# A change to a kernel

A Trainium2 kernel in Tile. Each change is traced through the code before it is run; then its result is given, and at the end why.

## The inputs

The reference program's inputs, by name, type and shape:

~~~text
L0_attn_x: float32 [4, 512, 256]
L0_attn_Wqk: float32 [256, 256]
L0_attn_bqk: float32 [256]
L0_attn_Wv: float32 [256, 256]
L0_attn_bv: float32 [256]
L0_attn_Wu: float32 [256, 256]
L0_attn_bu: float32 [256]
L0_attn_Wo: float32 [256, 256]
L0_attn_bo: float32 [256]
L0_attn_ln_g: float32 [256]
L0_attn_ln_b: float32 [256]
L0_ffn_gate_kernel: float32 [256, 8]
L0_ffn_w0_kernel: float32 [8, 256, 512]
L0_ffn_w1_kernel: float32 [8, 256, 512]
L0_ffn_wo_kernel: float32 [8, 512, 256]
~~~

## The kernel

This version passes the check below.

~~~python
import math
from contextlib import ExitStack
import concourse.bass as bass
import concourse.tile as tile
from concourse import mybir
from concourse._compat import with_exitstack
from concourse.masks import make_identity
F32 = mybir.dt.float32
I32 = mybir.dt.int32
U32 = mybir.dt.uint32
AF = mybir.ActivationFunctionType
ALU = mybir.AluOpType
AX = mybir.AxisListType
PSUM = bass.MemoryType.PSUM
ENGINES = (
    mybir.EngineType.PE, mybir.EngineType.Activation, mybir.EngineType.DVE,
    mybir.EngineType.Pool, mybir.EngineType.SP,
)
P = 128
LN_EPS = 1e-5
GUESS = 0.375**0.2
GUESS_BITS = 0x5F3759DF + round(math.log2(GUESS) * 2**23)
HEAD_DIM = 16
BANKS = 8
BANK = 512
HALF = 64
@with_exitstack
def kernel_body(
    ctx: ExitStack,
    tc: tile.TileContext,
    x: bass.AP,
    wqk: bass.AP,
    wv: bass.AP,
    wu: bass.AP,
    wo: bass.AP,
    cols: bass.AP,
    bv: bass.AP,
    bo: bass.AP,
    gate: bass.AP,
    w0: bass.AP,
    w1: bass.AP,
    w2: bass.AP,
    out: bass.AP,
):
    nc = tc.nc
    B, N, E = x.shape
    NE, _, M = w0.shape
    NT = N // P
    EC = E // P
    MC = M // P
    HPC = P // HEAD_DIM
    T = B * N
    TOPK = 2
    LATE = 3
    FULL = T * TOPK // P
    USUAL = FULL - NE // 2
    EARLY = 2 * N * TOPK // P - NE + 1
    SURE = T * TOPK // P - NE + 1
    SECOND = NE // 2
    REG = T + P
    ROW = E + 4
    OW = MC * E
    const = ctx.enter_context(tc.tile_pool(name="const", bufs=1))
    xpool = ctx.enter_context(tc.tile_pool(name="x", bufs=B))
    carry = ctx.enter_context(tc.tile_pool(name="carry", bufs=2))
    work = ctx.enter_context(tc.tile_pool(name="work", bufs=2))
    small = ctx.enter_context(tc.tile_pool(name="small", bufs=2))
    blk = ctx.enter_context(tc.tile_pool(name="blk", bufs=4))
    dram = ctx.enter_context(tc.tile_pool(name="dram", bufs=1, space=bass.MemoryType.DRAM))
    psum = ctx.enter_context(tc.tile_pool(name="psum", bufs=1, space=PSUM))
    banks = psum.tile([P, BANKS, BANK], F32, name="banks")
    used = [0]
    def bank(shape, name, n=1):
        at = (used[0] + used[0] % n) % BANKS
        used[0] = (at + n) % BANKS
        if n == 2:
            return banks[:, at : at + 2, 0 : shape[2]]
        tile_ = banks[:, at, 0 : math.prod(shape[1:])]
        if len(shape) == 3:
            tile_ = tile_.rearrange("p (a b) -> p a b", a=shape[1])
        return tile_
    SLOT = NT * E
    AT = {"kT": 0, "tok": 3, "feat": 9, "uT": 12, "kv": 15}
    COUNT = {"kT": 3, "tok": 6, "feat": 3, "uT": 3, "kv": 3}
    arena = const.tile([P, 16, SLOT], F32, name="arena")
    turns = dict.fromkeys(AT, 0)
    def att(tag):
        i = turns[tag] % COUNT[tag]
        turns[tag] += 1
        if tag == "kv":
            return arena[:, AT[tag], bass.ts(i, E)]
        return arena[:, AT[tag] + i, :]
    xg = dram.tile([NE * REG + P, ROW], F32, name="xg")
    whole = out.rearrange("b n e -> (b n) e")
    def load(name, src, more=0):
        p, *dims, n = src.shape
        t = const.tile([p, *dims, n + more], F32, tag=name, name=name)
        nc.sync.dma_start(out=t[:, :, 0:n] if more else t, in_=src)
        return t
    def load_x(b):
        t = xpool.tile([P, NT, E + NE], F32, tag="x", name=f"x_{b}")
        n = NT // 2 if b == 0 else NT
        for i in range(0, NT, n):
            nc.sync.dma_start(
                out=t[:, i : i + n, 0:E], in_=x[b].rearrange("(t p) e -> p t e", p=P)[:, i : i + n, :]
            )
        return t
    xs = [load_x(0)]
    wqk_sb = load("wqk", wqk.rearrange("(c p) h -> p c h", p=P))
    cols_sb = load("cols", cols)
    wv_sb = load("wv", wv.rearrange("(c p) h -> p c h", p=P), NE)
    nc.sync.dma_start(out=wv_sb[:, :, E:], in_=gate.rearrange("(c p) e -> p c e", p=P))
    xs.append(load_x(1))
    bv_sb = load("bv", bv.partition_broadcast(P))
    wu_sb = load("wu", wu.rearrange("(c p) h -> p c h", p=P))
    xs.append(load_x(2))
    bo_sb = load("bo", bo.partition_broadcast(P))
    bo_col = load("bo_col", bo.rearrange("(c p) -> p c", p=P))
    wo_sb = load("wo", wo.rearrange("(c p) h -> p c h", p=P), NE)
    for b in range(3, B):
        xs.append(load_x(b))
    hw_sb = [const.tile([P, NE * OW], F32, name=f"w{i}_sb") for i in range(2)]
    for e in range(NE):
        for i, src in enumerate((w0, w1)):
            nc.sync.dma_start(
                out=hw_sb[i][:, bass.ts(e, OW)].rearrange("p (c m) -> p c m", c=EC),
                in_=src[e].rearrange("(c p) m -> p c m", p=P),
            )
    w2_sb = arena[:, 0:NE, :].rearrange("p e w -> p (e w)")
    hidden_w2 = [*hw_sb, w2_sb]
    staging = [arena[:, 12 + i, :] for i in range(4)]
    more_staging = [arena[:, 9 + i, :] for i in range(7)]
    def load_w2():
        for e in range(NE):
            nc.sync.dma_start(
                out=arena[:, e, :].rearrange("p (c d) -> p c d", c=MC),
                in_=w2[e].rearrange("(c p) d -> p c d", p=P),
            )
    ident = const.tile([P, P], F32)
    make_identity(nc, ident)
    head_mask = const.tile([P, HPC, HEAD_DIM], F32)
    nc.gpsimd.memset(head_mask, 1.0)
    nc.gpsimd.affine_select(
        out=head_mask, in_=head_mask, compare_op=ALU.is_ge, fill=0.0, base=0,
        pattern=[[-HEAD_DIM, HPC], [0, HEAD_DIM]], channel_multiplier=1,
    )
    nc.gpsimd.affine_select(
        out=head_mask, in_=head_mask, compare_op=ALU.is_ge, fill=0.0, base=HEAD_DIM - 1,
        pattern=[[HEAD_DIM, HPC], [0, HEAD_DIM]], channel_multiplier=-1,
    )
    head_mask = head_mask.rearrange("p h d -> p (h d)")
    upto = const.tile([P, NE, NE], F32)
    nc.gpsimd.memset(upto, 1.0)
    nc.gpsimd.affine_select(
        out=upto, in_=upto, compare_op=ALU.is_ge, fill=0.0, base=0,
        pattern=[[1, NE], [-1, NE]], channel_multiplier=0,
    )
    earlier = const.tile([P, P], F32)
    nc.gpsimd.memset(earlier, 1.0)
    nc.gpsimd.affine_select(
        out=earlier, in_=earlier, compare_op=ALU.is_ge, fill=0.0, base=-1,
        pattern=[[1, P]], channel_multiplier=-1,
    )
    gate_sb = const.tile([P, EC, NE], F32, name="gate")
    gate_bo = const.tile([P, EC, NE], F32, name="gate_bo")
    bo_gate = const.tile([P, NE], F32, name="bo_gate")
    ones = const.tile([P, P], F32)
    nc.gpsimd.memset(ones, 1.0)
    def counting(name, shape, pattern, base=0, per_partition=0, dtype=F32):
        t = const.tile(shape, dtype, name=name)
        nc.gpsimd.iota(
            t, pattern=pattern, base=base, channel_multiplier=per_partition,
            allow_small_or_imprecise_dtypes=True,
        )
        return t
    token_i = counting("token", [P, B * NT], [[P, B * NT]], per_partition=1, dtype=I32)
    spare_i = counting("spare", [P, 1], [[0, 1]], per_partition=1, dtype=I32)
    experts = counting("experts", [P, NE], [[1, NE]])
    spread = counting("spread", [P, NE], [[REG // P, NE]])
    region = counting("region", [P, NE], [[REG, NE]])
    ends = counting("ends", [1, NE, T // P], [[0, NE], [P, T // P]], base=P)
    ordinal = counting("ordinal", [1, FULL, NE], [[1, FULL], [0, NE]])
    rows = counting("rows", [1, FULL], [[P, FULL]])
    step = const.tile([1, NE], F32, name="step")
    nc.gpsimd.memset(step, float(NE * REG))
    done = const.tile([1, NE], F32, name="done")
    empty = const.tile([P, ROW], F32, name="empty")
    nc.gpsimd.memset(empty, 0.0)
    nc.gpsimd.tensor_copy(empty[:, E + 1 : E + 2].bitcast(I32), spare_i)
    def apart(ins, b):
        for group in ("writes", "reads"):
            tc.declare_no_dep(ins.ins, group=group, reason="other rows of xg")
        tc.add_to_no_dep_group("writes", ins.ins)
        for known in range(b):
            tc.add_to_no_dep_group(f"after {known}", ins.ins)
    apart(nc.sync.dma_start(out=xg[NE * REG : NE * REG + P, :], in_=empty), 0)
    def layernorm(dst, src, b, which):
        mv = small.tile([P, NT, 2], F32, tag="mv", name=f"mv_{which}_{b}")
        for t in range(NT):
            st = small.tile([P, 6], F32, tag="st", name=f"st_{which}_{b}_{t}")
            nc.vector.bn_stats(out=st, in_=src[:, t, :])
            nc.vector.bn_aggr(out=mv[:, t, :], in_=st)
        var = small.tile([P, NT], F32, tag="var", name=f"var_{which}_{b}")
        nc.vector.tensor_scalar(var, mv[:, :, 1], LN_EPS, None, ALU.add)
        rs = small.tile([P, NT], F32, tag="rs3" if which == "3" else "rs", name=f"rs_{which}_{b}")
        nt = small.tile([P, NT], F32, tag="nt", name=f"nt_{which}_{b}")
        nc.vector.tensor_scalar(nt.bitcast(I32), var.bitcast(I32), 1, None, ALU.arith_shift_right)
        nc.vector.tensor_scalar(
            rs.bitcast(I32), nt.bitcast(I32), -1.0, float(GUESS_BITS), ALU.mult, ALU.add
        )
        nc.vector.tensor_tensor(nt, rs, rs, ALU.mult)
        nc.vector.tensor_tensor(nt, nt, var, ALU.mult)
        nc.vector.scalar_tensor_tensor(nt, nt, -1.25 / GUESS**3, nt, ALU.add, ALU.mult)
        nc.vector.scalar_tensor_tensor(rs, nt, 1.875 / GUESS, rs, ALU.add, ALU.mult)
        nc.vector.tensor_tensor(nt, rs, rs, ALU.mult)
        nc.vector.scalar_tensor_tensor(nt, nt, -0.5, var, ALU.mult, ALU.mult)
        nc.vector.scalar_tensor_tensor(rs, nt, 1.5, rs, ALU.add, ALU.mult)
        nc.vector.scalar_tensor_tensor(nt, mv[:, :, 0], -1.0, rs, ALU.mult, ALU.mult)
        state[which, b] = rs
        if which == "1":
            sd = small.tile([P, NT], F32, tag="sd", name=f"sd_{b}")
            nc.vector.tensor_tensor(sd, var, rs, ALU.mult)
            state["sd", b] = sd
        for t in range(NT):
            if t % 2:
                nc.scalar.activation(
                    dst[:, t, :], src[:, t, :], AF.Identity, bias=nt[:, t : t + 1], scale=rs[:, t : t + 1]
                )
            else:
                nc.vector.tensor_scalar(
                    dst[:, t, :], src[:, t, :], rs[:, t : t + 1], nt[:, t : t + 1], ALU.mult, ALU.add
                )
    def transposed(src, c, name):
        ps = bank([P, N], name)
        for t in range(NT):
            nc.tensor.transpose(ps[:, bass.ts(t, P)], src[:, t, bass.ts(c, P)], ident)
        return ps
    def halves(dst, ps):
        for i in range(0, N, N // 2):
            nc.scalar.copy(dst[:, i : i + N // 2], ps[:, i : i + N // 2])
    def attention(b):
        xb = xs[b]
        xn = att("tok").rearrange("p (t e) -> p t e", t=NT)
        layernorm(xn, xb[:, :, 0:E], b, "1")
        for t in range(NT):
            nc.gpsimd.tensor_tensor(xb[:, t, 0:E], xb[:, t, 0:E], bo_sb, ALU.add)
        yield
        xT = att("feat").rearrange("p (c n) -> p c n", c=EC)
        for c in range(EC):
            halves(xT[:, c, :], transposed(xn, c, f"xTp_{b}_{c}"))
        yield
        kT = att("kT").rearrange("p (c n) -> p c n", c=EC)
        for c in range(EC):
            ps = bank([P, N], f"qp_{b}_{c}")
            for k in range(EC):
                nc.tensor.matmul(
                    ps, lhsT=wqk_sb[:, k, bass.ts(c, P)], rhs=xT[:, k, :],
                    start=(k == 0), stop=(k == EC - 1),
                )
            ex = work.tile([P, N], F32, tag="ex", name=f"ex_{b}_{c}", bufs=4)
            nc.scalar.activation(ex, ps, AF.Exp, bias=cols_sb[:, 0, c : c + 1])
            nc.vector.tensor_scalar(ex, ex, 1.0, -1.0, ALU.min, ALU.add)
            nc.vector.scalar_tensor_tensor(
                kT[:, c, :], ps, cols_sb[:, 0, c : c + 1], ex, ALU.add, ALU.max
            )
        yield
        def project():
            for c in range(EC):
                ps = bank([P, N], f"up_{b}_{c}")
                for k in range(EC):
                    nc.tensor.matmul(
                        ps, lhsT=wu_sb[:, k, bass.ts(c, P)], rhs=xT[:, k, :],
                        start=(k == 0), stop=(k == EC - 1),
                    )
                nc.scalar.activation(uT[:, c, :], ps, AF.Silu, bias=cols_sb[:, 1, c : c + 1])
        v = att("tok").rearrange("p (t e) -> p t e", t=NT)
        for t0 in range(0, NT, 2):
            ps = bank([P, 2, E + NE], f"vp_{b}_{t0}", 2)
            for t in range(t0, t0 + 2):
                for k in range(EC):
                    nc.tensor.matmul(
                        ps[:, t - t0, :], lhsT=xT[:, k, bass.ts(t, P)], rhs=wv_sb[:, k, :],
                        start=(k == 0), stop=(k == EC - 1),
                    )
            vz = work.tile([P, 2, E], F32, tag="ex", name=f"vz_{b}_{t0}", bufs=4)
            nc.vector.tensor_tensor(
                vz, ps[:, :, 0:E], bv_sb.unsqueeze(1).to_broadcast([P, 2, E]), ALU.add
            )
            nc.vector.tensor_tensor(
                xb[:, t0 : t0 + 2, E:], ps[:, :, E:],
                state["sd", b][:, t0 : t0 + 2].unsqueeze(2).to_broadcast([P, 2, NE]), ALU.mult,
            )
            nc.scalar.activation(v[:, t0 : t0 + 2, :], vz, AF.Silu)
        uT = att("uT").rearrange("p (c n) -> p c n", c=EC)
        if b < LATE:
            project()
        if b == 0:
            ps = bank([P, NE], "gate_sum")
            for k in range(EC):
                nc.tensor.matmul(
                    ps, lhsT=ones, rhs=wv_sb[:, k, E:], start=(k == 0), stop=(k == EC - 1)
                )
            nc.vector.scalar_tensor_tensor(
                gate_sb, ps.unsqueeze(1).to_broadcast([P, EC, NE]), -1.0 / E, wv_sb[:, :, E:],
                ALU.mult, ALU.add,
            )
            for k in range(EC):
                nc.gpsimd.tensor_scalar(
                    gate_bo[:, k, :], gate_sb[:, k, :], bo_col[:, k : k + 1], None, ALU.mult
                )
            ps = bank([P, EC, E], "woTp")
            for k in range(EC):
                for c in range(EC):
                    nc.tensor.transpose(ps[:, k, bass.ts(c, P)], wo_sb[:, c, bass.ts(k, P)], ident)
            woT = work.tile([P, EC, E], F32, tag="ex", name="woT", bufs=4)
            nc.scalar.copy(woT, ps)
        yield
        kn = att("tok").rearrange("p (t e) -> p t e", t=NT)
        for t0 in range(0, NT, 2):
            ps = bank([P, 2, E], f"knp_{b}_{t0}")
            for t in range(t0, t0 + 2):
                for c in range(EC):
                    nc.tensor.transpose(
                        ps[:, t - t0, bass.ts(c, P)], kT[:, c, bass.ts(t, P)], ident
                    )
            nc.scalar.copy(kn[:, t0 : t0 + 2, :], ps)
        if b == 0:
            ps = bank([P, EC + 1, NE], "wog")
            for c in range(EC):
                for k in range(EC):
                    nc.tensor.matmul(
                        ps[:, c, :], lhsT=woT[:, k, bass.ts(c, P)], rhs=gate_sb[:, k, :],
                        start=(k == 0), stop=(k == EC - 1),
                    )
            for k in range(EC):
                nc.tensor.matmul(
                    ps[:, EC, :], lhsT=ones, rhs=gate_bo[:, k, :],
                    start=(k == 0), stop=(k == EC - 1),
                )
            nc.scalar.copy(wo_sb[:, :, E:], ps[:, 0:EC, :])
            nc.scalar.copy(bo_gate, ps[:, EC, :])
        yield
        kv = att("kv").rearrange("p (c n) -> p c n", c=EC)
        ps = bank([P, EC, HALF], f"kvp_{b}")
        for c in range(EC):
            for t in range(NT):
                for j in range(0, P, HALF):
                    here = bass.ds(c * P + j, HALF)
                    nc.tensor.matmul(
                        ps[j : j + HALF, c, :], lhsT=kn[:, t, here], rhs=v[:, t, here],
                        start=(t == 0), stop=(t == NT - 1), tile_position=(0, j),
                    )
        nc.gpsimd.tensor_tensor(
            xb[:, :, E:], xb[:, :, E:], bo_gate.unsqueeze(1).to_broadcast([P, NT, NE]), ALU.add
        )
        four = [P, EC, P // HALF, HALF]
        nc.vector.tensor_tensor(
            kv.rearrange("p c (j d) -> p c j d", d=HALF),
            ps.unsqueeze(2).to_broadcast(four),
            head_mask.rearrange("p (j d) -> p j d", d=HALF).unsqueeze(1).to_broadcast(four),
            ALU.mult,
        )
        yield
        o = att("tok").rearrange("p (t e) -> p t e", t=NT)
        for t0 in range(0, NT, 2):
            ps = bank([P, 2, E], f"op_{b}_{t0}")
            for t in range(t0, t0 + 2):
                for c in range(EC):
                    nc.tensor.matmul(
                        ps[:, t - t0, bass.ts(c, P)], lhsT=kT[:, c, bass.ts(t, P)],
                        rhs=kv[:, c, :], start=True, stop=True,
                    )
            nc.scalar.copy(o[:, t0 : t0 + 2, :], ps)
        if b >= LATE:
            project()
        yield
        layernorm(o, o, b, "2")
        yield
        yT = att("feat").rearrange("p (c n) -> p c n", c=EC)
        for c in range(EC):
            nc.scalar.activation(
                yT[:, c, :], transposed(o, c, f"oTp_{b}_{c}"), AF.Identity,
                bias=cols_sb[:, 3, c : c + 1], scale=cols_sb[:, 2, c : c + 1],
            )
            nc.vector.tensor_tensor(yT[:, c, :], yT[:, c, :], uT[:, c, :], ALU.mult)
        yield
        x1 = xb
        for t0 in range(0, NT, 2):
            ps = bank([P, 2, E + NE], f"ap_{b}_{t0}", 2)
            for t in range(t0, t0 + 2):
                for c in range(EC):
                    nc.tensor.matmul(
                        ps[:, t - t0, :], lhsT=yT[:, c, bass.ts(t, P)], rhs=wo_sb[:, c, :],
                        start=(c == 0), stop=(c == EC - 1),
                    )
            nc.vector.tensor_tensor(
                x1[:, t0 : t0 + 2, :], ps, xb[:, t0 : t0 + 2, :], ALU.add
            )
        ins = nc.scalar.dma_start(out=out[b].rearrange("(t p) e -> p t e", p=P), in_=x1[:, :, 0:E])
        tc.declare_no_dep(ins.ins, group="adds", reason="other rows of the output")
        for known in range(b):
            tc.add_to_no_dep_group(f"after {known}", ins.ins)
        yield
        hn = carry.tile([P, NT, TOPK, ROW], F32, tag="hn", name=f"hn_{b}")
        for k in range(TOPK):
            nc.gpsimd.tensor_copy(
                hn[:, :, k, E + 1 : E + 2].bitcast(I32), token_i[:, b * NT : (b + 1) * NT].unsqueeze(2)
            )
            nc.gpsimd.memset(hn[:, :, k, E + 2 : ROW], 0.0)
        mask = small.tile([P, NT + 1, NE], F32, tag="mask", name=f"mask_{b}")
        nc.gpsimd.tensor_copy(mask[:, 0, :], state["count"])
        ps = x1[:, :, E:]
        best = small.tile([P, NT, 8], F32, tag="best", name=f"best_{b}")
        chosen = small.tile([P, NT, 8], U32, tag="chosen", name=f"chosen_{b}")
        for t in range(NT):
            nc.vector.max(best[:, t, :], ps[:, t, :])
            nc.vector.max_index(chosen[:, t, :], best[:, t, :], ps[:, t, :])
        four = [P, NT, TOPK, NE]
        sel = small.tile(four, F32, tag="sel", name=f"sel_{b}")
        nc.vector.tensor_tensor(
            sel, chosen[:, :, 0:TOPK].unsqueeze(3).to_broadcast(four),
            experts.unsqueeze(1).unsqueeze(1).to_broadcast(four), ALU.is_equal,
        )
        nc.vector.tensor_tensor(mask[:, 1:, :], sel[:, :, 0, :], sel[:, :, 1, :], ALU.add)
        layernorm(hn[:, :, 0, 0:E], x1[:, :, 0:E], b, "3")
        for t in range(NT):
            nc.gpsimd.tensor_copy(hn[:, t, 1, 0:E], hn[:, t, 0, 0:E])
        two = small.tile([P, NT], F32, tag="two", name=f"two_{b}")
        nc.vector.tensor_tensor(two, best[:, :, 1], best[:, :, 0], ALU.subtract)
        nc.vector.tensor_tensor(two, two, state["3", b], ALU.mult)
        nc.scalar.activation(two, two, AF.Exp)
        sum_ = small.tile([P, NT], F32, tag="sum", name=f"sum_{b}")
        nc.vector.tensor_scalar(sum_, two, 1.0, None, ALU.add)
        nc.vector.reciprocal(hn[:, :, 0, E], sum_)
        nc.vector.tensor_tensor(hn[:, :, 1, E], hn[:, :, 0, E], two, ALU.mult)
        yield
        pos = bank([P, NT, NE], f"pos_{b}")
        nc.tensor.matmul(pos, lhsT=earlier, rhs=mask[:, 1:, :], start=True, stop=False)
        for d in range(NT):
            nc.tensor.matmul(
                pos[:, d:, :], lhsT=ones, rhs=mask[:, 0 : NT - d, :], start=False, stop=(d == NT - 1)
            )
        at = small.tile(four, F32, tag="at", name=f"at_{b}")
        nc.vector.tensor_tensor(at, sel, pos.unsqueeze(2).to_broadcast(four), ALU.mult)
        idx_i = small.tile([P, NT, TOPK], I32, tag="idx_i", name=f"idx_i_{b}")
        with nc.allow_low_precision("integers below 2^24"):
            nc.vector.tensor_reduce(idx_i, at, AX.X, ALU.add)
        count = small.tile([P, NE], F32, tag="count", name=f"count_{b}")
        nc.vector.tensor_reduce(count, mask.rearrange("p t e -> p e t"), AX.X, ALU.add)
        state["count"] = count
        for t in range(NT):
            if b == B - 1 and t > 0:
                yield
            for k in range(TOPK):
                ins = nc.gpsimd.indirect_dma_start(
                    out=xg[:, :], out_offset=bass.IndirectOffsetOnAxis(ap=idx_i[:, t, k : k + 1], axis=0),
                    in_=hn[:, t, k, :], in_offset=None,
                    bounds_check=NE * REG - 1, oob_is_err=True,
                )
                if b == B - 1:
                    tc.keep_in_program_order(ins)
                apart(ins, b)
    def total():
        tot = bank([P, NE], "tot")
        nc.tensor.matmul(tot, lhsT=ones, rhs=state["count"], start=True, stop=True)
        return tot
    def last_rows(tot):
        end = const.tile([1, NE], I32, name="end")
        nc.vector.tensor_copy(end, tot[0:1, :])
        few = const.tile([1, NE], F32, name="few")
        c = tmp([1, NE], "c", "last")
        nc.vector.tensor_tensor(c, tot[0:1, :], region[0:1], ALU.subtract)
        nc.vector.tensor_scalar(few, c, float(P), None, ALU.is_lt)
        first = const.tile([1, NE], I32, name="first")
        nc.vector.tensor_scalar(
            first, end, P.bit_length() - 1, P.bit_length() - 1,
            ALU.arith_shift_right, ALU.logical_shift_left,
        )
        nc.vector.scalar_tensor_tensor(first, few, float(NE * REG), first, ALU.mult, ALU.max)
        pairs = [
            (f"last_{e}", B - 1, (e, e + 1), [first[:, i : i + 1] for i in (e, e + 1)], None)
            for e in range(0, NE, 2)
        ]
        return pairs, first, end, few
    def pad(end):
        loads, starts = nc.values_load_multi_w_load_instructions(
            end, engines=[mybir.EngineType.SP], min_val=0, max_val=NE * REG,
            skip_runtime_bounds_check_because="a region's start and a count",
        )
        for ins in loads:
            tc.keep_in_program_order(ins)
        for row in starts:
            apart(nc.sync.dma_start(out=xg[bass.ds(row, P), :], in_=empty), B - 1)
    def tmp(shape, what, name):
        return small.tile(shape, F32, tag=what, name=f"{what}_{name}", bufs=1)
    def upto_each(new, name):
        sq = tmp([1, NE, NE], "sq", name)
        nc.vector.tensor_tensor(
            sq, new.unsqueeze(1).to_broadcast([1, NE, NE]), upto[0:1], ALU.mult
        )
        cum = tmp([1, NE], "cum", name)
        nc.vector.tensor_reduce(cum, sq, AX.X, ALU.add)
        return cum
    def listed(cum, base, n, name):
        nc.vector.tensor_tensor(
            step[:, 0 : NE - 1], base[:, 1:NE], base[:, 0 : NE - 1], ALU.subtract
        )
        grid = [1, n, NE]
        behind = tmp(grid, "behind", name)
        nc.vector.tensor_tensor(
            behind, ordinal[:, 0:n, :], cum.unsqueeze(1).to_broadcast(grid), ALU.is_ge
        )
        which = tmp([1, n], "which", name)
        nc.vector.tensor_reduce(which, behind, AX.X, ALU.add)
        nc.vector.tensor_tensor(
            behind, behind, step.unsqueeze(1).to_broadcast(grid), ALU.mult
        )
        first = tmp([1, n], "first", name)
        nc.vector.tensor_reduce(first, behind, AX.X, ALU.add)
        nc.vector.scalar_tensor_tensor(
            first, first, base[:, 0:1], rows[:, 0:n], ALU.add, ALU.add
        )
        table = const.tile([1, 2, n], I32, name=f"table_{name}")
        nc.vector.tensor_scalar(table[:, 0, :], first, float(NE * REG), None, ALU.min)
        nc.vector.tensor_scalar(table[:, 1, :], which, float(NE - 1), float(OW), ALU.min, ALU.mult)
        return table
    def seconds(first, end, few):
        new = tmp([1, NE], "new", "second")
        nc.vector.tensor_tensor(new, end, first, ALU.subtract)
        nc.vector.tensor_scalar(new, new, float(HALF), None, ALU.is_gt)
        cum = upto_each(new, "second")
        base = tmp([1, NE], "base", "second")
        nc.vector.tensor_tensor(base, cum, new, ALU.subtract)
        nc.vector.scalar_tensor_tensor(base, base, -float(P), first, ALU.mult, ALU.add)
        nc.vector.tensor_scalar(base, base, float(HALF), None, ALU.add)
        table = listed(cum, base, NE, "second")
        nc.vector.tensor_scalar(new, cum, float(USUAL - EARLY - SECOND), None, ALU.add)
        nc.vector.tensor_tensor(
            state["found"], state["cum"][:, NE - 1 : NE], new[:, NE - 1 : NE], ALU.max
        )
        nc.vector.tensor_reduce(new[:, 0:1], few, AX.X, ALU.max)
        nc.vector.scalar_tensor_tensor(
            state["found"], new[:, 0:1], float(FULL), state["found"], ALU.mult, ALU.max
        )
        only = const.tile([1, NE], I32, name="only")
        nc.vector.tensor_scalar(few, few, -float(NE * REG), float(NE * REG), ALU.mult, ALU.add)
        nc.vector.tensor_tensor(only, few, region[0:1], ALU.max)
        at = [[table[0:1, i, j : j + 1] for j in range(NE)] for i in range(2)]
        return [
            (f"second_{j}", B - 1, None, at[0][j : j + 2], at[1][j : j + 2])
            for j in range(0, SECOND, 2)
        ], [
            (f"second_{j}", B - 1, None, at[0][j : j + 1], at[1][j : j + 1])
            for j in range(SECOND, NE)
        ], [(f"few_{e}", B - 1, (e,), [only[:, e : e + 1]], None) for e in range(NE)]
    def plan(tot, n, b, name):
        vec = [1, NE]
        c = tmp(vec, "c", name)
        nc.vector.tensor_tensor(c, tot[0:1, :], region[0:1], ALU.subtract)
        full = [1, NE, T // P]
        over = tmp(full, "over", name)
        nc.vector.tensor_tensor(
            over, c.unsqueeze(2).to_broadcast(full), ends, ALU.is_ge
        )
        new = tmp(vec, "new", name)
        nc.vector.tensor_reduce(new, over, AX.X, ALU.add)
        if b == B - 1:
            nc.vector.tensor_tensor(new, new, done, ALU.subtract)
        cum = upto_each(new, name)
        cumex = tmp(vec, "cumex", name)
        nc.vector.tensor_tensor(cumex, cum, new, ALU.subtract)
        base = tmp(vec, "base", name)
        if b == B - 1:
            nc.vector.tensor_tensor(base, done, cumex, ALU.subtract)
            nc.vector.scalar_tensor_tensor(base, base, float(P), region[0:1], ALU.mult, ALU.add)
        else:
            nc.vector.scalar_tensor_tensor(base, cumex, -float(P), region[0:1], ALU.mult, ALU.add)
        table = listed(cum, base, n, name)
        if b == B - 1:
            state["found"] = const.tile([1, 1], I32, name="found")
            state["cum"] = const.tile(vec, F32, name="cum_full")
            nc.vector.tensor_copy(state["cum"], cum)
        else:
            nc.vector.tensor_scalar(done, cumex, -1.0, float(n), ALU.mult, ALU.add)
            nc.vector.scalar_tensor_tensor(done, done, 0.0, new, ALU.max, ALU.min)
        return [
            (f"{name}_{j}", b, None, [table[0:1, 0, j : j + 1]], [table[0:1, 1, j : j + 1]])
            for j in range(n)
        ]
    def read(entry, most, *engines):
        loads, (value,) = nc.values_load_multi_w_load_instructions(
            entry, engines=list(engines), min_val=0, max_val=most,
            skip_runtime_bounds_check_because="plan() keeps it within them",
        )
        for ins in loads:
            tc.keep_in_program_order(ins)
        return value
    def fetch(block):
        j, b, experts, rows, places = block
        g = blk.tile([P, ROW], F32, tag="g", name=f"g_{j}", bufs=8)
        n = P // len(rows)
        for i, row in enumerate(rows):
            row = read(row, NE * REG, mybir.EngineType.SP)
            ins = nc.sync.dma_start(out=g[bass.ts(i, n), :], in_=xg[bass.ds(row, n), :])
            tc.declare_no_dep(ins.ins, group=f"after {b}", reason="rows of batches up to b")
            tc.add_to_no_dep_group("reads", ins.ins)
        return block, g
    def turn(block, g):
        j, b, experts, rows, places = block
        ps = bank([P, EC, P], f"gp_{j}")
        for c in range(EC):
            nc.tensor.transpose(ps[:, c, :], g[:, bass.ts(c, P)], ident)
        gT = arena[:, 8, bass.ts(state["turned"] % 4, E)].rearrange("p (c n) -> p c n", c=EC)
        state["turned"] += 1
        nc.scalar.copy(gT, ps)
        if experts is not None:
            return block, [[(t, e * OW) for t in hidden_w2] for e in experts], g, gT
        own = len(rows) == 1
        at = read(places[-1], (NE - 1) * OW, mybir.EngineType.Activation, mybir.EngineType.DVE)
        spots = staging if b < B - 1 else more_staging
        w = [None] * 3
        for i, copy in enumerate((nc.scalar.copy, nc.vector.tensor_copy, nc.vector.tensor_copy)):
            if i < 2 or not own:
                w[i] = (spots[state["staged"] % len(spots)], 0)
                state["staged"] += 1
                copy(w[i][0], hidden_w2[i][:, bass.ds(at, OW)])
        return block, [w] if own else [[None] * 3, w], g, gT
    def weights(i, block, w):
        return [
            known[i] or (hidden_w2[i], read(block[4][u], (NE - 1) * OW, mybir.EngineType.PE))
            for u, known in enumerate(w)
        ]
    def half(i, block, w, g, gT):
        ps = bank([P, MC, P], f"hp_{block[0]}_{i}")
        w = weights(i, block, w)
        if len(w) == 1:
            (t, at), = w
            for m in range(MC):
                for k in range(EC):
                    nc.tensor.matmul(
                        ps[:, m, :], lhsT=t[:, bass.ds(at + k * M + m * P, P)],
                        rhs=gT[:, k, :], start=(k == 0), stop=(k == EC - 1),
                    )
            return ps
        for k in range(EC):
            for u, (t, at) in enumerate(w):
                here = bass.ts(u, HALF)
                nc.tensor.matmul(
                    ps.rearrange("p m n -> p (m n)")[here, :], lhsT=gT[:, k, here],
                    rhs=t[:, bass.ds(at + k * M, M)], start=(k == 0), stop=(k == EC - 1),
                    tile_position=(0, u * HALF),
                )
        return ps
    def hidden(s, block, w, g, gT):
        ps = half(1, block, w, g, gT)
        it = work.tile([P, MC, P], F32, tag="ex", name=f"it_{block[0]}", bufs=4)
        nc.vector.tensor_tensor(it, s, ps, ALU.mult)
        return block, w, g, it
    def flip(block, w, g, it):
        ps = bank([P, MC, P], f"itp_{block[0]}")
        for m in range(MC):
            nc.tensor.transpose(ps[:, m, :], it[:, m, :], ident)
        it = work.tile([P, MC, P], F32, tag="ex", name=f"itT_{block[0]}", bufs=4)
        nc.scalar.copy(it, ps)
        return block, w, g, it
    def finish(block, w, g, it):
        j, b, experts, rows, places = block
        ps = bank([P, E], f"eo_{j}")
        w = weights(2, block, w)
        for m in range(MC):
            for u, (t, at) in enumerate(w):
                here = bass.ts(u, P // len(w))
                nc.tensor.matmul(
                    ps[here, :], lhsT=it[:, m, here], rhs=t[:, bass.ds(at + m * E, E)],
                    start=(m == 0), stop=(m == MC - 1),
                    tile_position=None if len(w) == 1 else (0, u * HALF),
                )
        if block in rare:
            k = rare.index(block)
            nc.vector.tensor_scalar(state["made"][:, k, :], ps, g[:, E : E + 1], None, ALU.mult)
            nc.vector.tensor_copy(state["whose"][:, k : k + 1], g[:, E + 1 : E + 2].bitcast(I32))
            return
        ys = blk.tile([P, E], F32, tag="ys", name=f"ys_{j}")
        nc.vector.tensor_scalar(ys, ps, g[:, E : E + 1], None, ALU.mult)
        for u in range(len(w)):
            here = bass.ts(u, P // len(w))
            if u:
                ins = nc.gpsimd.tensor_copy(
                    g[0:HALF, E + 1 + u : E + 2 + u].bitcast(I32), g[here, E + 1 : E + 2].bitcast(I32)
                )
                tc.keep_in_program_order(ins)
            ins = nc.gpsimd.indirect_dma_start(
                out=whole[:, :],
                out_offset=bass.IndirectOffsetOnAxis(
                    ap=g[0 : P // len(w), E + 1 + u : E + 2 + u].bitcast(I32), axis=0
                ),
                in_=ys[here, :], in_offset=None,
                bounds_check=T - 1, oob_is_err=True, compute_op=ALU.add,
            )
            if b < B - 1:
                tc.keep_in_program_order(ins)
            tc.declare_no_dep(ins.ins, group=f"after {b}", reason="tokens of batches up to b")
            tc.add_to_no_dep_group("adds", ins.ins)
    fetched, turned, made, rare = [], [], [], []
    def advance(block=None):
        if block is not None:
            fetched.append(fetch(block))
        if fetched and (len(fetched) > 1 or block is None):
            turned.append(turn(*fetched.pop(0)))
        block = turned.pop(0) if turned and (len(turned) > 1 or not fetched) else None
        if block:
            s = work.tile([P, MC, P], F32, tag="s", name=f"s_{block[0][0]}")
            nc.scalar.activation(s, half(0, *block), AF.Silu)
        ready = made.pop(0) if made else None
        two = ready and len(ready[1]) == 2
        if two:
            ready = flip(*ready)
        elif ready:
            finish(*ready)
        if block:
            made.append(hidden(s, *block))
        if two:
            finish(*ready)
    state = {"staged": 0, "turned": 0, "count": spread}
    STAGES = 12
    W2_AT = 9
    begin = [0, 4, 8, 12]
    other = {17: 0, 19: 0, 20: 1, 21: 1}
    running = [attention(b) for b in range(B)]
    ready = []
    for at in range(max(begin) + STAGES + NT - 1):
        for b in reversed(range(B)):
            n = int(begin[b] <= at < begin[b] + STAGES + (NT - 1) * (b == B - 1))
            for _ in range(other.get(at, n) if b == B - 2 else n):
                next(running[b], None)
        if at == begin[B - 1] + W2_AT:
            load_w2()
        if at == begin[1] + STAGES:
            ready += [None] * 3 + plan(total(), EARLY, 1, "early")
        if at == begin[B - 1] + STAGES:
            tot = const.tile([1, NE], F32, name="tot")
            nc.vector.tensor_copy(tot, total()[0:1, :])
            last, first, end, few = last_rows(tot)
        if ready:
            block = ready.pop(0)
            if block:
                advance(block)
    for block in ready:
        advance(block)
    pad(end)
    state["found"] = const.tile([1, 1], I32, name="found")
    blocks = plan(tot, FULL - EARLY, B - 1, "full")
    middle = blocks[SURE - EARLY : USUAL - EARLY]
    for block in last[:2]:
        advance(block)
    pairs, alone, small_ones = seconds(first, end, few)
    for block in last[2:]:
        advance(block)
    for i in range(max(len(middle), len(pairs))):
        for block in middle[i : i + 1] + pairs[i : i + 1]:
            advance(block)
    for block in blocks[: SURE - EARLY]:
        advance(block)
    while fetched or turned or made:
        advance()
    many = read(state["found"], 2 * FULL, *ENGINES)
    with tc.If(many > USUAL - EARLY):
        state["made"] = xpool.tile([P, NT, E], F32, tag="x", name="rare_made")
        lists = xpool.tile([P, NT, E], F32, tag="x", name="lists").rearrange("p t e -> p (t e)")
        numbers, state["whose"] = lists[:, 0:N], lists[:, N : N + NT]
        nc.gpsimd.iota(
            numbers, pattern=[[1, N]], base=0, channel_multiplier=0, allow_small_or_imprecise_dtypes=True
        )
        sums = [xpool.tile([P, NT, E], F32, tag="x", name=f"sums_{i}") for i in range(2)]
        for name, some in (
            ("full", blocks[USUAL - EARLY :]), ("second", alone),
            ("few", small_ones[:NT]), ("more", small_ones[NT:]),
        ):
            rare[:] = some
            for block in some:
                advance(block)
            while fetched or turned or made:
                advance()
            for b in range(B):
                to = out[b].rearrange("(t p) e -> p t e", p=P)
                nc.sync.dma_start(out=sums[b % 2], in_=to)
                at = []
                for k in range(NT):
                    at.append(work.tile([P, N], F32, tag="ex", name=f"at_{name}_{b}_{k}", bufs=4))
                    nc.vector.tensor_scalar(
                        at[k], numbers, state["whose"][:, k : k + 1], None, ALU.is_equal
                    )
                nc.vector.tensor_scalar(state["whose"], state["whose"], -float(N), None, ALU.add)
                for t in range(NT):
                    ps = bank([P, E], f"spread_{name}_{b}_{t}")
                    for k in range(NT):
                        nc.tensor.matmul(
                            ps, lhsT=at[k][:, bass.ts(t, P)], rhs=state["made"][:, k, :],
                            start=(k == 0), stop=(k == NT - 1),
                        )
                    nc.vector.tensor_tensor(sums[b % 2][:, t, :], sums[b % 2][:, t, :], ps, ALU.add)
                nc.sync.dma_start(out=to, in_=sums[b % 2])
_OUT = ((4, 512, 256), "float32")
def kernel(**inputs):
    import numpy as _np
    import concourse.bacc as _bacc
    import concourse.tile as _tile
    from concourse import mybir as _mybir
    from concourse.bass_utils import run_bass_kernel_spmd as _run
    def given(name):
        return _np.ascontiguousarray(inputs[name])
    laid = {
        "x": given("L0_attn_x"),
        "wqk": given("L0_attn_Wqk"),
        "wv": given("L0_attn_Wv"),
        "wu": given("L0_attn_Wu"),
        "wo": given("L0_attn_Wo"),
        "cols": _np.ascontiguousarray(
            _np.stack(
                [given(n).reshape(-1, 128) for n in ("L0_attn_bqk", "L0_attn_bu", "L0_attn_ln_g", "L0_attn_ln_b")]
            ).transpose(2, 0, 1)
        ),
        "bv": given("L0_attn_bv"),
        "bo": given("L0_attn_bo"),
        "gate": given("L0_ffn_gate_kernel"),
        "w0": given("L0_ffn_w0_kernel"),
        "w1": given("L0_ffn_w1_kernel"),
        "w2": given("L0_ffn_wo_kernel"),
    }
    nc = _bacc.Bacc("TRN2", target_bir_lowering=False, num_devices=1)
    args = [
        nc.dram_tensor(f"in_{n}_dram", a.shape, _mybir.dt.from_np(a.dtype), kind="ExternalInput").ap()
        for n, a in laid.items()
    ]
    args.append(nc.dram_tensor("out_0_dram", _OUT[0], _mybir.dt.from_np(_np.dtype(_OUT[1])), kind="ExternalOutput").ap())
    with _tile.TileContext(nc) as tc:
        kernel_body(tc, *args)
    r = _run(nc, [{f"in_{n}_dram": a for n, a in laid.items()}], core_ids=[0])
    return r.results[0]["out_0_dram"]
~~~

## The check

Each version is built for the chip and then run in the instruction-level simulator with its race detector on. The run must end, and the outputs must be finite and agree with the reference within bounds. A version can fail by a data race, a semaphore race, a deadlock, NaN or inf, wrong values, a read of memory that it has not written, or a refusal by the build. The simulator fills memory that was never written with NaN and refuses most reads of bytes that still belong to an earlier tile. Tile gives a tile its slot at its first write; tiles of one tag take their slots in the order in which the code first writes them, while other ready work may be reordered; a deadlock over slots is found when the kernel is built.

## Change 1, to the kernel above

~~~diff
--- before.py
+++ after.py
@@ -187,6 +187,14 @@
     empty = const.tile([P, ROW], F32, name="empty")
     nc.gpsimd.memset(empty, 0.0)
     nc.gpsimd.tensor_copy(empty[:, E + 1 : E + 2].bitcast(I32), spare_i)
+    def behind(ins):
+        if "behind" in state:
+            tc.add_manual_dep(
+                ins.ins, state["behind"].name,
+                mybir.DependencyInfo(mybir.DependencyClass.NoSync, mybir.DependencyReason.DATA),
+                reason="behind",
+            )
+        state["behind"] = ins.ins
     def apart(ins, b):
         for group in ("writes", "reads"):
             tc.declare_no_dep(ins.ins, group=group, reason="other rows of xg")
@@ -458,7 +466,8 @@
                     bounds_check=NE * REG - 1, oob_is_err=True,
                 )
                 if b == B - 1:
-                    tc.keep_in_program_order(ins)
+                    behind(ins)
+                    state.setdefault("late", []).append(ins.ins)
                 apart(ins, b)
     def total():
         tot = bank([P, NE], "tot")
@@ -604,6 +613,13 @@
             ins = nc.sync.dma_start(out=g[bass.ts(i, n), :], in_=xg[bass.ds(row, n), :])
             tc.declare_no_dep(ins.ins, group=f"after {b}", reason="rows of batches up to b")
             tc.add_to_no_dep_group("reads", ins.ins)
+            if b == B - 1:
+                for known in state.pop("late", []):
+                    tc.add_manual_dep(
+                        ins.ins, known.name,
+                        mybir.DependencyInfo(mybir.DependencyClass.Sync, mybir.DependencyReason.DATA),
+                        reason="rows of the last batch",
+                    )
         return block, g
     def turn(block, g):
         j, b, experts, rows, places = block
@@ -698,7 +714,7 @@
                 bounds_check=T - 1, oob_is_err=True, compute_op=ALU.add,
             )
             if b < B - 1:
-                tc.keep_in_program_order(ins)
+                behind(ins)
             tc.declare_no_dep(ins.ins, group=f"after {b}", reason="tokens of batches up to b")
             tc.add_to_no_dep_group("adds", ins.ins)
     fetched, turned, made, rare = [], [], [], []
~~~

### Trace

1. Hunks in order.
- Hunk 1 adds `behind(ins)`: a NoSync edge from `ins` to `state["behind"]`, then stores `ins`. It touches no buffer.
- Hunk 2, in `attention`: for b = 3 the scatters into `xg` lose `keep_in_program_order`, gain `behind(ins)` and are collected in `state["late"]`.
- Hunk 3, in `fetch`: the first read of `xg` with b == 3 pops `late` and takes a Sync edge to each of those scatters.
- Hunk 4, in `finish`: for b < 3 the accumulating scatters into `whole` swap `keep_in_program_order` for `behind(ins)`.
No shape, tag, bank or index changes.

2. Constants. B=4, N=512, E=256, NT=4, T=2048, FULL=32. `max` over 8 logits and `small_ones[:NT]`, `[NT:]` fit NE=8. Then EARLY = 16−8+1 = 9, SURE = 25, USUAL = 28, SECOND = 4. `state` is assigned after `behind` is defined but before its first call, so the name resolves.

3. Direction of the edges. `tc.issue_after` adds an edge "to" an instruction from those that queue behind it, so `from_inst` is the dependent one. Hunks 1 and 3 both pass the later-traced instruction as `from_inst`, so both edges point back in trace order.

4. Trace order of the chained instructions. The loop runs at = 0..26.
- Batch 1 runs `next` at 4..15. At at = 16 `ready` gets 3 × None and 9 early blocks; None pops at 16, 17, 18 and blocks 0..8 advance at 19..27 (the last in the trailing loop).
- Batch 3 begins at 12. `attention` has 11 plain yields, so the 12th `next`, at 23, runs `pos`, `count` and the t = 0 scatters. t = 1, 2, 3 follow at 24, 25, 26.
- `advance`: call 1 fetches early_0; call 2 turns it and, since `fetched` is non-empty and `turned` has one entry, goes no further; call 3 (at 21) runs `half` and `hidden`; call 4 (at 22) runs `finish(early_0)`.
- The chain is: add0, S(t0,k0), S(t0,k1), add1, S(t1) ×2, add2, S(t2) ×2, add3, S(t3) ×2, add4 (at 26), add5 (trailing), then add6, add7, add8 during the next three advances.

5. Can the chain close a cycle? All members are GpSimd DMAs chained in trace order. add6 is traced in `advance(last[0])`, after that call's `fetch`, which waits on the 8 scatters; those precede add6 in the chain and need only `hn`, `idx_i` and add0..add3. Slots: `g` has `bufs=8`; at the fetch of last_0, early_0..5 are finished in trace, and its slot (the ninth-plus `g`, tenth write) needs one release from add0 or add1, both earlier in the chain. `ys` (4 slots) for add4 needs add0 complete, which waits on nothing later. Every wait points backward, so the build meets no cycle here.

6. What leaves with `keep_in_program_order`? It constrained issue order on the GpSimd queue. The GpSimd `tensor_copy` for `u = 1`, which occurs only in two-row blocks with b = 3, keeps its own `keep_in_program_order`. That copy's data passes through `g`, a tracked tile. The Trainium skill (DMA: Bandwidth & Descriptors) states that two DMAs on one queue are not ordered in completion, so the removed call supplied no data ordering between DMAs.

7. Do reads of `xg` still wait on batch 3's scatters? `apart(ins, 3)` declares the scatter free of groups "writes" and "reads", then adds it to "writes", "after 0", "after 1", "after 2". A fetch with b = 3 declares `group="after 3"`; `for known in range(b)` never exceeds "after 2", so that group is empty. Each b = 3 fetch is traced after at = 26, so each keeps its tracked read-after-write on all 8 scatters and on the `pad` DMAs. Early fetches (b = 1) skip members of "after 1", among them the scatters of batches 2 and 3, and read only full blocks counted after batch 1; those rows differ from the ones later batches fill.

8. Does one Sync set on a single fetch suffice? `state.pop("late", [])` empties on i = 0 of last_0; i = 1 and all later fetches get no manual edge. Step 7 shows they do not depend on it: the empty "after 3" group leaves their own edges in place. A question remains on tracking: each scatter names `xg[:, :]` whole, and the 8 scatters plus 8 pads are mutually exempt. If the tracker kept only the latest writer, a fetch would see the last `pad` DMA alone; yet fetches must also wait for batch 2's scatters and seven other pads, none touched by the removed lines, so the mechanism covering them is unaltered. The tracker's lines are not printed. The manual edge only adds waits.

9. Accumulates into `whole`. Each add declares no dependency on "after b" and joins "adds". "after 1" holds the `out[b]` stores of batches 2 and 3 and the later `xg` writes, not the adds. So add j+1 keeps a tracked dependency on add j through `whole[:, :]`, which the same skill page requires, since an accumulating DMA beside another write of the same bytes loses data. The NoSync edge add4 → add5 joins a pair that also has this tracked edge; an added edge names no removal. Stores `out[2]`, `out[3]` declare "adds" exempt and touch tokens 1024..2047, while early blocks hold tokens below 1024. Padding rows of `empty` carry token p with weight 0, but plan's early blocks are full: at least 16−8+1 = 9 full blocks exist.

10. Can the scheduler now move something harmfully? The b = 3 adds were never kept in order; their tracked edges to earlier adds and to `out[3]` remain. `hn` and `idx_i` (2 slots each) are released after their scatters as tracked readers. Inside `tc.If` all blocks have b = 3 and are in `rare`, so `finish` returns early, `behind` is not called, and `late` is already empty: no manual edge crosses the conditional.

11. Weighing. No cycle appears (step 5), no data edge is removed (steps 6, 7, 9), and arithmetic is untouched. The riskiest accesses are the b = 3 fetches after the first, which get no manual edge; `tc.declare_no_dep(ins.ins, group=f"after {b}")` with the empty "after 3" group closes them. Residual risks, in rank: a race if the manual NoSync edge on add4..add8 displaced the tracked one, then a slot deadlock from a new order. Neither follows from the printed lines. The version is expected to pass.

Verdict before the run: it passes the check (chance of passing: 77 in 100).

### Result

The version passed the check.

## Why change 1 passed

A near version failed with a data race:

~~~text
RaceCondition: Single-core race (core 0)
READ(xg_80) without proper synchronization with prior op WRITE(xg_80) that updates DMASW1_49 to 80, but this READ only waited on DMASW1_49 >= 64. Both are SDMA packets (numbered per (queue, engine) ring, over the whole run, in the order their producers registered them): prior is packet #33 on SWDGE queue 0 (qPoolDynamic) engine 1; current is packets on HWDGE queue of SP (qSPDynamicHW) engines 0,1,2,3,4,5,6,7,8,9,10,11,12,13,14,15 (#56 on engine 0): different DMA queues, and nothing but a waited semaphore orders packets across queues. Remedy: wait the earlier DMA's semaphore before issuing the  [cut]
[cut]
~~~

From that version to this one:

~~~diff
--- before.py
+++ after.py
@@ -468,4 +468,5 @@
                 if b == B - 1:
                     behind(ins)
+                    state.setdefault("late", []).append(ins.ins)
                 apart(ins, b)
     def total():
@@ -613,4 +614,11 @@
             tc.declare_no_dep(ins.ins, group=f"after {b}", reason="rows of batches up to b")
             tc.add_to_no_dep_group("reads", ins.ins)
+            if b == B - 1:
+                for known in state.pop("late", []):
+                    tc.add_manual_dep(
+                        ins.ins, known.name,
+                        mybir.DependencyInfo(mybir.DependencyClass.Sync, mybir.DependencyReason.DATA),
+                        reason="rows of the last batch",
+                    )
         return block, g
     def turn(block, g):
~~~

The weakest place is the first read of `xg` for the last batch, in `fetch`. Hunk 2 takes `tc.keep_in_program_order(ins)` off batch 3's 8 scatters (NT = 4, TOPK = 2) and leaves `behind(ins)`, a NoSync edge that adds no semaphore wait. The lines that hold it are `state.setdefault("late", []).append(ins.ins)` and the `DependencyClass.Sync` edges from the first b = 3 fetch to each `known`.

The near version lacks exactly these lines. Its message shows a read of `xg` on SP's queue waiting on `DMASW1_49 >= 64` while a GpSimd-queue write raises that semaphore to 80: one DMA of 16 short. The pair is likely a batch 3 scatter and a b = 3 fetch; the message names neither.

The remedy stands in the message and in the Trainium skill (DMA: Bandwidth & Descriptors), which agree: before a DMA that reads what another DMA wrote, have the issuing engine wait on the writer's completion semaphore. Later b = 3 fetches are likely covered because SP issues them behind that wait; their order is inferred, not shown.

In the original kernel the 8 scatters carried `keep_in_program_order`, which was likely what made the fetch's wait cover all of them; the builder's lines are not printed. The pass is the simulator's; the chip is not run.

The trace in hindsight. The pass was reached by a wrong cause: step 7's empty "after 3" group decided it, not the Sync edges.
- Step 7, "each keeps its tracked read-after-write on all 8 scatters": without the Sync edges a read waited for 64, not 80.
- Step 8, "Step 7 shows they do not depend on it": the near version, lacking only `late` and those edges, races.
- Step 11, "the empty "after 3" group closes them": that group is empty in the failing version too.

- Step 6, "the removed call supplied no data ordering between DMAs": the original passes, and the near version, which differs from it only by `behind` in place of that call, races between two DMAs. Step 11's "no data edge is removed" leans on this.

Steps 8 and 9 rested on unprinted tracker lines, and step 6 on the unprinted lines of `keep_in_program_order`; step 8 raised the real doubt and dropped it. The result shows no slot deadlock and no detected race among the adds.

To carry over. When `keep_in_program_order` is replaced by NoSync edges on DMA writes that are declared free of one another, check that the first DMA reading those bytes from another queue has a Sync edge to every such write. An empty exemption group on the reader does not show that its wait covers them all.
